# A change to a kernel

A Trainium2 kernel in raw Bass. Each change is traced through the code before it is run; then its result is given, and at the end why.

## The inputs

From the reference program:

~~~python
kernel_name = 'mk_gps_d1_gnn_r8_4ab911'
~~~

The reference program's inputs, by name, type and shape:

~~~text
x: float32 [1250, 1024]
src: int32 [20000]
dst: int32 [20000]
L0_gnn_W: float32 [1024, 1024]
L0_gnn_a: float32 [1, 2048]
L0_mix_proj_mat: float32 [64, 128]
L0_mix_wq: float32 [1024, 1024]
L0_mix_bq: float32 [1024]
L0_mix_wk: float32 [1024, 1024]
L0_mix_bk: float32 [1024]
L0_mix_wv: float32 [1024, 1024]
L0_mix_bv: float32 [1024]
L0_mix_wo: float32 [1024, 1024]
L0_mix_bo: float32 [1024]
L0_mix_ln1_g: float32 [1024]
L0_mix_ln1_b: float32 [1024]
L0_mix_w1: float32 [1024, 512]
L0_mix_b1: float32 [512]
L0_mix_w2: float32 [512, 1024]
L0_mix_b2: float32 [1024]
L0_mix_ln2_g: float32 [1024]
L0_mix_ln2_b: float32 [1024]
L0_ffn_w_gate: float32 [512, 1024]
L0_ffn_w_up: float32 [512, 1024]
L0_ffn_w_down: float32 [1024, 512]
~~~

## The kernel

This version passes the check below. Parts that the changes do not touch are left out, as marked.

~~~python
from contextlib import ExitStack
import concourse.bass as bass
import numpy as np
from concourse import mybir
ALU = mybir.AluOpType
ACT = mybir.ActivationFunctionType
AX = mybir.AxisListType
F32 = mybir.dt.float32
F32R = mybir.dt.float32r
BF16 = mybir.dt.bfloat16
FP16 = mybir.dt.float16
I32 = mybir.dt.int32
U16 = mybir.dt.uint16
N, D = 1250, 1024
E = 20000
T = 125
NT = N // T
T16 = T // 16 * 16
MOVED = 32
HALF_D = NT // 2
HALF = HALF_D * T
K8 = D // 128
# ... lines 23 to 25 left out
PARTS_OF_S = 2
S_PART = -(-N // PARTS_OF_S)
S_WIDTH = 628
WINDOWS = NT * PARTS_OF_S
# ... lines 30 to 35 left out
LN_EPS = 1e-5
# ... lines 37 to 48 left out
class Place:
    def __init__(self, nc, base, size):
        self.nc, self.at, self.end = nc, base, base + size
    def put(self, name, shape, dt):
        tensor = self.nc.alloc_sbuf_tensor_at(name, shape, dt, offset=self.at)
        self.at += (int(np.prod(shape[1:])) * SIZES[dt] + 31) // 32 * 32
        assert self.at <= self.end, name
# ... lines 56 to 109 left out
def count_and_second_norm(core):
    nc, inp = core.nc, core.inp
    x2_hi, x2_lo = core.x2_hi, core.x2_lo
    with ExitStack() as ctx:
# ... lines 114 to 121 left out
        iota_k = over_lo.put("iota_k", [T, WINDOWS, 128], FP16)
        tab = over_lo.put("tab", [WINDOWS, 3, CHUNKS], F32)
        hit = over_lo.put("hit", [WINDOWS, 3, CHUNKS], F32)
        row2 = over_lo.put("row2", [WINDOWS, 2, CHUNKS], F32)
        span = over_keys.put("span", [WINDOWS, 4], F32)
        span_i = over_keys.put("span_i", [1, 2, WINDOWS], I32)
        hot_s = over_lo.put("hot_s", [T, HOT, S_WIDTH], BF16)
        hot_k = over_keys.put("hot_k", [T, HOT, 128], BF16)
        zeros = over_keys.put("zeros", [T, T], BF16)
        zero_rows = over_keys.put("zero_rows", [T, 420], BF16)
        junk = over_lo.put("junk", [T, D], BF16)
        x2 = over_lo.put("x2_rows", [128, 2, K8, T], F32)
        minus_half = core.minus_half
        mean_sq = over_keys.put("mean_square", [T, NT], F32)
        var2 = over_keys.put("var2", [T, NT], F32)
        p_w = core.psum[:, 0:3]
        p_t = core.psum[:, 2:4]
        p_cnt = core.psum[:, 4:8].rearrange("p (t b) n -> p t b n", t=TURNS)
        p_ends = p_t[:, 0, :]
        p_bound = p_t[:, 1, :]
        p_span = p_t[:, 1, 4 * EDGE_ROWS:]
        p_cols = p_t[:, 1, :]
        s_edges = core.sem("edges_loaded")
        s_efl = core.sem("edges_as_floats")
        s_prep = core.sem("identity_zeroed")
        s_ident = core.ident_ready
        s_iota = core.sem("iotas_written")
        s_split = core.sem("edges_split_into_keys")
        s_pad = core.sem("ends_padded")
        s_tr = core.sem("edge_transposes_done")
        s_ends = core.sem("edge_tables_ready")
        s_step = core.sem("span_step")
        s_spant = core.sem("spans_transposed")
        s_span = core.sem("spans_ready")
        s_hot = core.sem("onehots_ready")
        s_used = core.sem("onehot_slots_free")
        s_zero = core.sem("zero_operands_ready")
        s_tile = core.sem("window_counted")
        s_kept = core.sem("counts_kept")
        s_cst = core.counts_stored
        s_x = [core.sem(f"x_row_tile_loaded{i}") for i in range(NT)]
        s_stat = core.sem("first_stat_step")
        s_rstd = core.sem("rstd_step")
        s_half = core.sem("minus_half_ready")
        s_vt = core.sem("vectors_transposed")
        s_gb = core.sem("columns_ready")
        s_z = core.sem("z4_ready")
        s_t = core.sem("z4_transposed")
        s_x2 = core.sem("x2_ready")
        s_hi = core.sem("x2_hi_ready")
        s_lo = core.sem("x2_lo_ready")
        def kept(t):
            return core.x_in[:, 0, t % 2 * 512:t % 2 * 512 + S_WIDTH // 2].bitcast(U16)[:, 0:S_PART]
        def load_span(engine, t, registers):
            engine.reg_load(list(registers), span_i[0:1, :, t:t + 1].rearrange("p a t -> p (a t)"))
# ... lines 177 to 188 stand in the diff
            sp.dma_start(edges_i[:, 0], inp["src"].rearrange("(g c e) -> g c e", g=EDGE_ROWS, c=2)).then_inc(s_edges, 16)
            sp.dma_start(edges_i[:, 1], inp["dst"].rearrange("(g c e) -> g c e", g=EDGE_ROWS, c=2)).then_inc(s_edges, 16)
            for i in range(NT):
                core.move(sp, xr[i], core.x_tiles[i], s_x[i])
            for name in COLUMNS:
                sp.dma_start(core.vectors[COLUMN_AT[name], :], inp[name].rearrange("(k p) -> k p", p=128)
                             ).then_inc(core.vectors_loaded, 16)
            for which in range(3):
                core.load_mix(sp, which, 0)
            for t in range(WINDOWS):
                sp.wait_ge(s_kept, t + 1)
                core.move(sp, core.counts_of_keys[t * T:(t + 1) * T, :], kept(t), s_cst[t % 2])
        @block.gpsimd
        def _(pool):
            pool.memset(core.ident[:], 0.0).then_inc(s_prep, 1)
            pool.wait_ge(s_prep, 1)
            pool.affine_select(out=core.ident[:], in_=core.ident[:], compare_op=ALU.not_equal, fill=1.0,
                               base=0, pattern=[[-1, 128]], channel_multiplier=1).then_inc(s_ident, 1)
            pool.memset(ends[:, CHUNKS:, :], FLT_MAX).then_inc(s_pad, 1)
            pool.iota(tab[:, 0, :], pattern=[[0, CHUNKS]], base=-KEY_SHIFT, channel_multiplier=T,
                      allow_small_or_imprecise_dtypes=True).then_inc(s_iota, 1)
            pool.iota(tab[:, 1, :], pattern=[[0, CHUNKS]], base=T - KEY_SHIFT, channel_multiplier=T,
                      allow_small_or_imprecise_dtypes=True).then_inc(s_iota, 1)
            pool.iota(tab[:, 2, :], pattern=[[1, CHUNKS]], base=-CHUNKS, channel_multiplier=0,
                      allow_small_or_imprecise_dtypes=True).then_inc(s_iota, 1)
            pool.iota(iota_s[:], pattern=[[1, S_WIDTH]], base=0, channel_multiplier=0,
                      allow_small_or_imprecise_dtypes=True).then_inc(s_iota, 1)
            pool.iota(iota_k[:, :, 0:T], pattern=[[T, WINDOWS], [1, T]], base=-KEY_SHIFT, channel_multiplier=0,
                      allow_small_or_imprecise_dtypes=True).then_inc(s_iota, 1)
            pool.memset(zeros[:], 0.0).then_inc(s_zero, 1)
# ... lines 219 to 252 stand in the diff
                col = slice(i, i + 1)
                act.wait_ge(s_x[i], MOVED)
                act.wait_ge(s_stat, 3 * i)
                act.activation(junk[:], xr[i][:], ACT.Identity, accum_out=core.mean[:, col]).then_inc(s_stat, 1)
                act.wait_ge(s_stat, 3 * i + 1)
                act.mul(core.negmean[:, col], core.mean[:, col], -1.0 / D).then_inc(s_stat, 1)
                act.wait_ge(s_stat, 3 * i + 2)
                act.activation(junk[:], xr[i][:], ACT.Square, bias=core.negmean[:, col],
                               accum_out=core.var[:, col]).then_inc(s_stat, 1)
            def keep_counts(t):
                act.wait_ge(s_tile, t + 1)
                if t >= 2:
                    act.wait_ge(s_cst[t % 2], MOVED * (t // 2))
                for n, (a, w) in enumerate(BANK_PIECES):
                    w = min(w, S_PART - a)
                    last = act.activation(kept(t)[:, a:a + w], p_cnt[0:T, t % TURNS, n, 0:w], ACT.Copy)
                last.then_inc(s_kept, 1)
            def normalise(i):
                col = slice(i, i + 1)
                act.activation(xr[i][:], xr[i][:], ACT.Identity, scale=core.ln_scale[:, col],
                               bias=core.ln_shift[:, col]).then_inc(s_z, 1)
            def affine(i):
                if i >= 2:
                    act.wait_ge(s_lo, i - 1)
                for k in range(K8):
                    if k % 4 == 0:
                        act.wait_ge(s_t, 2 * i + k // 4 + 1)
                    g = core.cols[:, COLUMN_AT["L0_mix_ln1_g"].start + k:COLUMN_AT["L0_mix_ln1_g"].start + k + 1]
                    b = core.cols[:, COLUMN_AT["L0_mix_ln1_b"].start + k:COLUMN_AT["L0_mix_ln1_b"].start + k + 1]
                    last = act.activation(x2[:, i % 2, k, :], p_t[:, k // 4, (k % 4) * T:(k % 4 + 1) * T], ACT.Identity,
                                          scale=g, bias=b)
                    if k % 4 == 3:
                        last.then_inc(s_x2, 1)
                act.wait_ge(s_x2, 2 * i + 2)
                act.activation(x2_hi[:, :, i * T:(i + 1) * T], x2[:, i % 2], ACT.Copy).then_inc(s_hi, 1)
            def keep_values(n):
                a, w = THIRDS[n]
                act.wait_ge(core.third_done, n + 1)
                act.activation(core.v_t[:, a:a + w], p_w[:, n, 0:w], ACT.Identity,
                               bias=core.cols[:, COLUMN_AT["L0_mix_bv"].start:COLUMN_AT["L0_mix_bv"].start + 1]).then_inc(core.values_kept, 1)
            for i in range(NT):
                first_stats(i)
            for t in range(FIRST_WINDOWS):
                keep_counts(t)
                if t == 0:
                    for which in range(3):
                        act.wait_ge(core.mix_loaded[which], 16)
                        act.activation(core.mix_hi[which][:], core.mix_in[which][:], ACT.Copy).then_inc(core.mix_hi_ready[which], 1)
            act.wait_ge(s_rstd, RSTD_STEPS)
            for i in range(2):
                normalise(i)
# ... lines 304 to 309 stand in the diff
                if t in VALUES_KEPT:
                    keep_values(VALUES_KEPT[t])
                keep_counts(t)
        @block.vector
        def _(dve):
            dve.wait_ge(s_edges, 32)
            dve.tensor_copy(edges_f[:], edges_i[:]).then_inc(s_efl, 1)
            dve.wait_ge(s_efl, 1)
            sources, keys = edges_f[:, 0], edges_f[:, 1]
            split = [0]
            def split_step(ins):
                split[0] += 1
                ins.then_inc(s_split, 1)
                dve.wait_ge(s_split, split[0])
            split_step(dve.tensor_scalar(part_of_s[:], sources, float(S_PART), float(-KEY_SHIFT), ALU.is_ge, ALU.add))
            for n in range(2, PARTS_OF_S):
                split_step(dve.scalar_tensor_tensor(part_of_s[:], sources, float(n * S_PART), part_of_s[:], ALU.is_ge, ALU.add))
            split_step(dve.scalar_tensor_tensor(keys, keys, float(PARTS_OF_S), part_of_s[:], ALU.mult, ALU.add))
            dve.tensor_reduce(bounds[:, 0, :], keys, AX.X, ALU.min).then_inc(s_efl, 1)
            dve.tensor_reduce(bounds[:, 1, :], keys, AX.X, ALU.max).then_inc(s_efl, 1)
            split_step(dve.scalar_tensor_tensor(sources, part_of_s[:], float(-S_PART), sources, ALU.mult, ALU.add))
            split_step(dve.tensor_scalar(sources, sources, float(-S_PART * KEY_SHIFT), None, ALU.add))
            dve.wait_ge(s_tr, 1)
            dve.tensor_copy(row2[:].rearrange("p a (g c) -> p a g c", c=2),
                            p_bound[0:WINDOWS, 0:4 * EDGE_ROWS].rearrange("p (a c g) -> p a g c", a=2, c=2)).then_inc(s_ends, 1)
            dve.wait_ge(s_pad, 1)
            for a in range(2):
                dve.tensor_copy(ends[:, 0:CHUNKS, a:a + 1].rearrange("p (g c) a -> p g (c a)", c=2),
                                p_ends[0:T, 2 * a * EDGE_ROWS:(2 * a + 2) * EDGE_ROWS].rearrange("p (c g) -> p g c", c=2)
                                ).then_inc(s_ends, 1)
            dve.wait_ge(s_ends, 3)
            dve.wait_ge(s_iota, 3)
            step = [0]
            def chain(ins):
                step[0] += 1
                ins.then_inc(s_step, 1)
                dve.wait_ge(s_step, step[0])
            chain(dve.tensor_tensor(hit[:, 0], row2[:, 0], tab[:, 1], ALU.is_lt))
            chain(dve.tensor_tensor(hit[:, 1], row2[:, 1], tab[:, 0], ALU.is_ge))
            chain(dve.tensor_tensor(hit[:, 0], hit[:, 0], hit[:, 1], ALU.mult))
            chain(dve.tensor_tensor(hit[:, 1], hit[:, 0], tab[:, 2], ALU.mult))
            chain(dve.tensor_reduce(span[:, 0:1], hit[:, 1], AX.X, ALU.min))
            chain(dve.tensor_scalar(span[:, 0:1], span[:, 0:1], float(CHUNKS), float(CHUNKS - 1), ALU.add, ALU.min))
            chain(dve.tensor_scalar(hit[:, 2], tab[:, 2], float(CHUNKS + 1), None, ALU.add))
            chain(dve.tensor_tensor(hit[:, 1], hit[:, 0], hit[:, 2], ALU.mult))
            chain(dve.tensor_reduce(span[:, 2:3], hit[:, 1], AX.X, ALU.max))
            chain(dve.tensor_scalar(span[:, 3:4], span[:, 0:1], 1.0, None, ALU.add))
            chain(dve.tensor_tensor(span[:, 1:2], span[:, 2:3], span[:, 3:4], ALU.max))
            dve.wait_ge(s_spant, 1)
            dve.tensor_copy(span_i[:], p_span[0:1, 0:2 * WINDOWS].rearrange("p (a t) -> p a t", a=2)).then_inc(s_span, 1)
            dve.wait_ge(s_span, 1)
            dve.wait_ge(s_iota, 5)
            def keep_lo(i):
                dve.wait_ge(s_hi, i + 1)
                cols = slice(i * T, (i + 1) * T)
# ... lines 365 to 369 left out
            with dve.register("chunks_done") as done, dve.register("first_chunk0") as r0, dve.register("past_chunk0") as r1, \
# ... lines 371 to 374 left out
                def window_onehots(t):
                    first, past = groups_of(dve, spans[t % 2])
                    if t + 1 < WINDOWS:
                        load_span(dve, t + 1, spans[(t + 1) % 2])
                    with dve.Fori(first, past, HOT) as g:
                        before = dve.snap(done, min_val=0, max_val=WINDOWS * (CHUNKS + HOT))
                        for j in range(HOT):
                            dve.wait_ge(s_used, before + j + 1)
                            at = bass.ds(g + j, 1)
                            dve.tensor_scalar(hot_s[:, j, :], iota_s[:], ends[:, at, 0:1].rearrange("p a b -> p (a b)"), None,
                                              ALU.is_equal)
                            dve.tensor_scalar(hot_k[:, j, 0:T], iota_k[:, t, 0:T], ends[:, at, 1:2].rearrange("p a b -> p (a b)"),
# ... lines 387 to 392 left out
                for t in range(2, WINDOWS):
                    if t == 3:
                        mix_low(VALUE)
                    if t == KEYS_LOW:
                        mix_low(KEY)
                    for i in AFTER[t - 2]:
# ... lines 399 to 401 left out
        def _(pe):
# ... lines 403 to 405 left out
            for a in range(2):
                for c in range(2):
                    pe.matmul(p_bound[0:WINDOWS, (2 * a + c) * EDGE_ROWS:(2 * a + c + 1) * EDGE_ROWS],
                              bounds[:, a, c:c + 1].to_broadcast([EDGE_ROWS, WINDOWS]), ident[0:EDGE_ROWS, 0:EDGE_ROWS],
# ... lines 410 to 418 left out
            for a in range(2):
                last = pe.transpose(p_span[0:1, a * WINDOWS:(a + 1) * WINDOWS], span[:, a:a + 1], ident[0:WINDOWS, 0:WINDOWS])
# ... lines 421 to 423 left out
            def transposes(i):
                pe.wait_ge(s_z, i + 1)
                if i == 0:
                    pe.wait_ge(s_gb, 1)
                for half in range(2):
                    if i:
                        pe.wait_ge(s_x2, 2 * i - 1 + half)
                    for n in range(4):
                        k = 4 * half + n
                        last = pe.transpose(p_t[:, half, n * T:(n + 1) * T], xr[i][:, k * 128:(k + 1) * 128], ident[0:T, 0:T])
                    last.then_inc(s_t, 1)
            def first_run(run, first, past):
                which, n = (VALUE, KEY)[run // 3], run % 3
                a, w = THIRDS[n]
                if first == 0:
                    pe.wait_ge(core.mix_lo_ready[which], 1)
                    if which == VALUE:
                        pe.wait_ge(s_lo, (a + w - 1) // T + 1)
                        if n == 2:
                            pe.wait_ge(s_x2, 2 * NT)
                    else:
                        pe.wait_ge(core.values_kept, n + 1)
                hi, lo = core.mix_hi[which], core.mix_lo[which]
                for k in range(first, past):
                    for m, (left, right) in enumerate(((lo, x2_hi), (hi, x2_lo), (hi, x2_hi))):
                        last = pe.matmul(p_w[:, n, 0:w], left[:, k, :], right[:, k, a:a + w],
                                         start=(k == 0 and m == 0), stop=(k == K8 - 1 and m == 2))
                if past == K8:
                    last.then_inc(core.third_done, 1)
            with pe.register("chunks_done") as done, pe.register("first_chunk0") as r0, pe.register("past_chunk0") as r1, \
                    pe.register("first_chunk1") as r2, pe.register("past_chunk1") as r3:
                spans = [(r0, r1), (r2, r3)]
                pe.reg_mov(done, 0)
                load_span(pe, 0, spans[0])
                def count_window(t):
                    if t >= TURNS:
                        pe.wait_ge(s_kept, t - TURNS + 1)
                    for n, (a, w) in enumerate(BANK_PIECES):
                        pe.matmul(p_cnt[0:T, t % TURNS, n, 0:w], zeros[:], zero_rows[:, 0:w], start=True, stop=False)
                    first, past = groups_of(pe, spans[t % 2])
                    if t + 1 < WINDOWS:
                        load_span(pe, t + 1, spans[(t + 1) % 2])
                    with pe.Fori(first, past, HOT):
                        before = pe.snap(done, min_val=0, max_val=WINDOWS * (CHUNKS + HOT))
                        for j in range(HOT):
                            pe.wait_ge(s_hot, before + j + 1)
                            for n, (a, w) in enumerate(BANK_PIECES):
                                last = pe.matmul(p_cnt[0:T, t % TURNS, n, 0:w], hot_k[:, j, 0:T], hot_s[:, j, a:a + w], start=False, stop=False)
                            last.then_inc(s_used, 1)
                        pe.reg_add(done, done, HOT)
                    for n, (a, w) in enumerate(BANK_PIECES):
                        last = pe.matmul(p_cnt[0:T, t % TURNS, n, 0:w], zeros[:], zero_rows[:, 0:w], start=False, stop=True)
                    last.then_inc(s_tile, 1)
                count_window(0)
                pe.wait_ge(core.vectors_loaded, 16 * len(COLUMNS))
                pe.transpose(p_cols[:, 0:COLUMN_COUNT], core.vectors[:], ident[0:COLUMN_COUNT, 0:COLUMN_COUNT]).then_inc(s_vt, 1)
                for t in range(1, WINDOWS):
                    count_window(t)
                    for i in AFTER.get(t, ()):
                        transposes(i)
                    for part in RUNS.get(t, ()):
                        first_run(*part)
def attend_over_edges(core):
    nc, inp = core.nc, core.inp
    h_hi, h_lo = core.h_hi, core.h_lo
    SLOTS = 3
    with ExitStack() as ctx:
        place = Place(nc, core.attend_at, core.last_piece_at - core.attend_at)
        b2 = place.put("b2", [T, D], F32)
        al_all = core.attn_t[0:T]
        counts = core.counts
        odd = [place.put(name, [T, NT, T], dt) for name, dt in (("z1", F32), ("a_hi1", F32R), ("a_lo1", F32R))]
        x_in = core.x_in
        low = place.put("low", [T, 3, H_COLS], F32)
        high = place.put("high", [T, 3, H_COLS], F32)
        gnn = core.keys_place().put("gnn", [T, 2, D], F32)
        rsum = place.put("rsum", [T, 2], F32)
        p_o = core.psum[:, 0:6].rearrange("p (a b) n -> p a b n", a=2)
        last_h = core.last_h_of(core.psum)
        AL_AT = [None] + [(6 + (i - 1) // 4, (i - 1) % 4) if i < NT - 1 else (3, 0) for i in range(1, NT)]
        def kept_in(kind, i, first, past):
            if i % 2:
                return odd[kind][:, first:past].rearrange("p d s -> p (d s)")
            whole = core.first_weights[kind][:, :, 0:HALF]
            return whole[:, 1, (first - HALF_D) * T:(past - HALF_D) * T] if first else whole
        def like(i, first, ap):
            if i % 2 or first:
                return ap.rearrange("p d s -> p (d s)")
            return ap.rearrange("p (h d) s -> p h (d s)", h=2)
        def stationary(kind, i, d):
            if i % 2:
                return odd[kind][:, d, :]
            return core.first_weights[kind][:, d // HALF_D, d % HALF_D * T:(d % HALF_D + 1) * T]
        s_hhi9 = core.sem("last_h_hi_kept")
        s_dots9 = core.sem("last_dot_products_done")
        s_h9 = core.sem("last_h_lo_kept")
        s_al = core.sem("al_spread_in_psum")
        s_alk = core.sem("al_spread_kept")
        s_cnt = [core.sem(f"counts_loaded{i}") for i in range(SLOTS)]
        s_z = core.sem("scores_ready")
        s_y = core.sem("leaky_ready")
        s_e = core.sem("edge_exp_ready")
        s_a = core.sem("edge_weights_ready")
        s_ahi = core.sem("a_hi_ready")
        s_alo = core.sem("a_lo_ready")
        s_o = core.sem("attended_in_psum")
        s_rs = core.sem("row_sum_step")
        s_m = core.sem("below_zero_ready")
        s_em = core.sem("below_zero_exp")
        s_hp = core.sem("above_zero_ready")
        s_elu = core.sem("elu_ready")
# ... lines 535 to 537 left out
        PARTS = [(0, HALF_D, NT - 1), (0, NT - 1, NT)] + [(i, 0, NT) for i in range(1, NT)]
# ... lines 539 to 633 left out
        def _(dve):
            def scores(n):
# ... lines 636 to 643 left out
                here = kept_in(0, i, first, past)
                al = al_all[:, i * T:(i + 1) * T]
                if i % 2 or first:
                    dve.tensor_tensor(here.rearrange("p (d s) -> p d s", d=w), al.rearrange("p (a s) -> p a s", a=1).to_broadcast([T, w, T]),
                                      core.ar[:, first:past].rearrange("p (d a) -> p d a", a=1).to_broadcast([T, w, T]),
                                      ALU.add).then_inc(s_z, 1)
                else:
                    shape = [T, 2, HALF_D, T]
                    dve.tensor_tensor(here.rearrange("p h (d s) -> p h d s", d=HALF_D),
# ... lines 653 to 656 left out
                dve.scalar_tensor_tensor(here, here, SLOPE, here, ALU.mult, ALU.max).then_inc(s_y, 1)
            def weights(n):
                i, first, past = PARTS[n]
                here = kept_in(0, i, first, past)
                dve.wait_ge(s_e, n + 1)
                wait_counts(dve, i)
                dve.scalar_tensor_tensor(here, here, FLT_MAX, like(i, first, counts[:, i % SLOTS, first:past]), ALU.min, ALU.mult
# ... lines 664 to 709 left out
        def _(pe):
            def third(i, n, ds):
                cols = slice(n * H_COLS, (n + 1) * H_COLS)
# ... lines 713 to 729 left out
            third(0, 0, range(HALF_D))
            third(0, 1, range(HALF_D))
            pe.wait_ge(s_dots9, 2)
            for i in range(1, NT):
                bank, at = AL_AT[i]
                last = pe.matmul(core.psum[0:T, bank, at * T:(at + 1) * T], core.al[:, i:i + 1].to_broadcast([T, T]),
                                 core.ident[0:T, 0:T], start=True, stop=True)
            last.then_inc(s_al, 1)
            third(0, 2, range(HALF_D))
# ... lines 739 to 746 left out
COLUMN_AT = {name: slice(n * K8, n * K8 + (FF // 128 if name == "L0_mix_b1" else K8)) for n, name in enumerate(COLUMNS)}
COLUMN_COUNT = COLUMN_AT["L0_mix_b1"].stop
STEPS = 5
CHUNK = 2 * T
V_GROUPS = [(0, 3), (3, 3), (6, 4)]
def linear_attention_and_node_features(core):
    nc, inp = core.nc, core.inp
    x2_hi, x2_lo = core.x2_hi, core.x2_lo
    with ExitStack() as ctx:
# ... lines 756 to 759 left out
        early_lo.at += (4 * N + 31) // 32 * 32
# ... lines 761 to 786 left out
        TERNARY_AT = {5: range(0, 3), 6: range(3, 6), 7: range(6, 9), 8: range(9, 12)}
        TURNS_AT = ((0, 1), (0, 6), (1, 3))
# ... lines 789 to 791 left out
        xt = [[over_values.put(f"xt_{half}{i}", [128, K8, T], F32R) for half in ("hi", "lo")] for i in range(2)]
        xt_hi, xt_lo = [[pair[half] for pair in xt] for half in range(2)]
# ... lines 794 to 898 left out
        def _(sp):
# ... lines 900 to 902 left out
            for p in range(2):
                sp.wait_ge(core.counts_stored[p], MOVED * WINDOWS // 2)
# ... lines 905 to 947 left out
        def _(pool):
# ... lines 949 to 963 left out
            for n, half in enumerate((proj_lo, proj_hi)):
                pool.tensor_tensor(proj_both[:, n], f32(half[:, 0]), f32(half[:, 1]), ALU.add).then_inc(s_prep, 1)
# ... lines 966 to 1004 left out
        def _(act):
# ... lines 1006 to 1008 left out
            def keep_run(which, j, n):
# ... lines 1010 to 1012 left out
                if which == QUERY:
                    for h in range(2):
                        head = slice(h * DH, (h + 1) * DH)
# ... lines 1016 to 1056 left out
            def keep_attention(j, c):
                act.wait_ge(s_at, STEPS * j + c + 1)
                for h in range(2):
                    head = slice(h * DH, (h + 1) * DH)
                    last = act.activation(attn_t[head, c * CHUNK:(c + 1) * CHUNK], p_at(c)[head, h * CHUNK:(h + 1) * CHUNK], ACT.Copy)
                last.then_inc(s_atc, 1)
            def normalise(i):
                core.wait_x(act, i, i % 2)
                col = slice(i, i + 1)
                act.activation(x_in[:, i % 2, :], x_in[:, i % 2, :], ACT.Identity, scale=core.rstd[:, col],
                               bias=core.xn_shift[:, col]).then_inc(s_xn, 1)
# ... lines 1068 to 1214 left out
        def _(dve):
            def keep_run(which, j, n):
                a, w = THIRDS[n]
                dve.wait_ge(s_kqhi, 6 * j + (3 if which == QUERY else 0) + n + 1)
                if which == QUERY:
                    for h in range(2):
                        head, other = slice(h * DH, (h + 1) * DH), slice((1 - h) * DH, (2 - h) * DH)
# ... lines 1222 to 1241 left out
            def add_attention(j, c):
                dve.wait_ge(s_atc, STEPS * j + c + 1)
                for h in range(2):
                    head, other = slice(h * DH, (h + 1) * DH), slice((1 - h) * DH, (2 - h) * DH)
                    here = attn_t[head, c * CHUNK:(c + 1) * CHUNK]
                    last = dve.tensor_tensor(here, here, p_at(c)[other, h * CHUNK:(h + 1) * CHUNK], ALU.add)
# ... lines 1248 to 1386 left out
            dve.tensor_tensor(zf.rearrange("p (d s) -> p d s", d=HALF_D),
                              core.attn_t[0:T, 0:T].rearrange("p (a s) -> p a s", a=1).to_broadcast([T, HALF_D, T]),
                              core.ar[:, 0:HALF_D].rearrange("p (d a) -> p d a", a=1).to_broadcast([T, HALF_D, T]),
# ... lines 1390 to 1394 left out
            dve.scalar_tensor_tensor(zf, zf, FLT_MAX, core.counts[:, 0, 0:HALF_D].rearrange("p d s -> p (d s)"), ALU.min,
# ... lines 1396 to 1399 left out
        def _(pe):
# ... lines 1401 to 1414 left out
            def key_run(j, n, first=0, past=K8):
                if first == 0:
                    pe.wait_ge(s_vt, 3 * j + n + 1)
                product(KEY, j, n, first, past)
# ... lines 1419 to 1422 left out
            def transpose_v(j, group):
# ... lines 1424 to 1426 left out
                for i in range(count):
                    tile = slice((first + i) * T, (first + i + 1) * T)
# ... lines 1429 to 1436 left out
            def key_phases(j, k):
                pe.wait_ge(s_klo, 3 * j + (2 * T * (k + 1) - 1) // 417 + 1)
                slot_free(pe, s_part, j, k)
                for i in range(2):
                    tile = slice((2 * k + i) * T, (2 * k + i + 1) * T)
# ... lines 1442 to 1483 left out
            def transposes(i):
                pe.wait_ge(s_xn, i + 1)
                if i == 0:
                    pe.wait_ge(s_klo, 3 * PAIRS)
                    pe.wait_ge(s_trlo, 4 * LAST_PAIR + 3)
                elif i == 2:
                    pe.wait_ge(s_part, done(LAST_PAIR, 2 * STEPS - 1))
                else:
                    pe.wait_ge(s_tlo, i)
                for k in range(K8):
                    last = pe.transpose(p_xt(i)[:, k // 4, (k % 4) * T:(k % 4 + 1) * T], x_in[:, i % 2, k * 128:(k + 1) * 128],
                                        core.ident[0:T, 0:T])
                last.then_inc(s_xt, 1)
            def matmuls(i, n, k):
                for m, (left, right) in enumerate(((xt_lo, gnn_w_hi), (xt_hi, gnn_w_lo), (xt_hi, gnn_w_hi))):
                    last = pe.matmul(p_h(i)[:, n, :], left[i % 2][:, k, :], right[:, k, n * 512:(n + 1) * 512],
                                     start=(k == 0 and m == 0), stop=(k == K8 - 1 and m == 2))
                return last
            def first_products(i, ks):
                if ks[0] == 0:
                    pe.wait_ge(s_tlo, i + 1)
                    if i == 0:
                        pe.wait_ge(s_qlo, 3 * LAST_PAIR + 2)
                    elif i == 1:
                        pe.wait_ge(s_qlo, 3 * LAST_PAIR + 3)
                        pe.wait_ge(s_kvs, 2 * PAIRS)
                    else:
                        pe.wait_ge(s_hdone, i - 1)
                for k in ks:
                    if i == 0:
                        lows_done(pe, k)
                    for n in range(2):
                        last = matmuls(i, n, k)
                if ks[-1] == K8 - 1:
                    last.then_inc(s_h, 1)
            def total_of_magnitudes():
                pe.wait_ge(s_mag, PIECES)
                pe.wait_ge(s_ones, 4)
                pe.wait_ge(s_atk, STEPS * PAIRS)
                pe.matmul(p_tot[:, 0:PIECES], ones, mag[:], start=True, stop=True).then_inc(s_tot, 1)
            def products(i):
                pe.wait_ge(s_tlo, i + 1)
                pe.wait_ge(s_hdone, i - 1)
                at = dict(zip(TURNS_AT, TERNARY_AT.get(i - 1, ())))
                for n in range(2):
                    for k in range(K8):
                        if (n, k) in at:
                            turn(at[n, k])
                        if (i, n, k) == (5, 0, 1):
                            total_of_magnitudes()
                        last = matmuls(i, n, k)
                last.then_inc(s_h, 1)
            def turn(n):
                if n == 0:
                    pe.wait_ge(s_ib, 1)
                pe.wait_ge(s_tern, 2 * n + 2)
                pe.wait_ge(s_wk, n)
                for b in range(8):
                    at = b if n < 8 else b % 2 * 4 + b // 2
# ... lines 1543 to 1551 stand in the diff
            key_run(0, 2, 0, half)
            transpose_v(0, 2)
            key_phases(0, 1)
            key_run(0, 2, half, K8)
            with pe.Fori(0, PAIRS - 1) as j:
                for k in range(STEPS):
                    if k + 2 < STEPS:
                        key_phases(j, k + 2)
                    else:
                        query_phases(j, k + 2)
                    if k < 3:
                        query_run(j, k)
                    else:
                        value_run(j + 1, k - 3)
                    accumulate_kv(j, k)
                query_phases(j, 7)
                value_run(j + 1, 2, 0, 2)
                transpose_kv(j)
                value_run(j + 1, 2, 2, K8)
                attend(j, 5)
                for k in (6, 7):
                    query_phases(j, k + 2)
                    key_run(j + 1, k - 6)
                    transpose_v(j + 1, k - 6)
                    attend(j, k)
                key_phases(j + 1, 0)
                key_run(j + 1, 2, 0, half)
                transpose_v(j + 1, 2)
                attend(j, 8)
                key_phases(j + 1, 1)
                key_run(j + 1, 2, half, K8)
                attend(j, 9)
            j = LAST_PAIR
            key_phases(j, 2)
            query_run(j, 0)
            transposes(0)
            accumulate_kv(j, 0)
            key_phases(j, 3)
            query_run(j, 1, 0, half)
            transposes(1)
            query_run(j, 1, half, K8)
            accumulate_kv(j, 1)
            key_phases(j, 4)
            pe.wait_ge(s_tlo, 2)
            query_run(j, 2, 0, half)
            query_phases(j, 5)
            query_run(j, 2, half, K8)
            accumulate_kv(j, 2)
            first_products(0, (0, 1))
            accumulate_kv(j, 3)
            query_phases(j, 6)
            first_products(0, (2, 3))
# ... lines 1604 to 1613 left out
            first_products(1, range(0, half))
            attend(j, 7)
            transposes(2)
            first_products(1, range(half, K8))
            attend(j, 8)
            first_products(2, range(0, half))
            attend(j, 9)
            transposes(3)
            first_products(2, range(half, K8))
# ... lines 1623 to 1629 left out
def project_attention(core):
# ... lines 1631 to 1635 left out
    with ExitStack() as ctx:
# ... lines 1637 to 1640 left out
        core.wo_parts = lambda k: (core.wo_first[:, 0], core.wo_first[:, 1]) if k == 0 else (w_rest[:, 0, k - 1], w_rest[:, 1, k - 1])
# ... lines 1642 to 1680 left out
        s_stat = core.sem("x1_stat_step")
# ... lines 1682 to 1704 left out
        def _(act):
# ... lines 1706 to 1709 left out
            def normalise(i):
                act.wait_ge(s_step, RSTD_STEPS * (i + 1))
                act.activation(z[:, i], x1[:, i, :], ACT.Identity, scale=core.rstd2[:, i:i + 1],
                               bias=core.ln_shift[:, i:i + 1]).then_inc(s_z, 1)
            def residual(i):
                core.wait_x(act, i, i % 2)
                act.activation(xn[:, i % 2], x_in[:, i % 2], ACT.Identity, scale=core.rstd[:, i:i + 1],
                               bias=core.xn_shift[:, i:i + 1]).then_inc(s_xn, 1)
# ... lines 1718 to 1723 left out
            def stats(i):
                col = slice(i, i + 1)
                act.wait_ge(s_x1, i + 1)
                act.mul(core.negmean[:, col], core.mean[:, col], -1.0 / D).then_inc(s_stat, 1)
                act.wait_ge(s_stat, 2 * i + 1)
                act.activation(junk[:], x1[:, i, :], ACT.Square, bias=core.negmean[:, col],
                               accum_out=core.var[:, col]).then_inc(s_stat, 1)
# ... lines 1731 to 1758 left out
        def _(pool):
# ... lines 1760 to 1767 left out
            pool.wait_ge(s_stat, 2)
            row_rstd(core, pool, s_step, 0, 0, small)
            for i in range(2, NT):
                add_bias(i)
                pool.wait_ge(s_stat, 2 * i)
                row_rstd(core, pool, s_step, RSTD_STEPS * (i - 1), i - 1, small)
            pool.wait_ge(s_step, RSTD_STEPS * (NT - 1))
        @block.vector
        def _(dve):
            def keep_zt_lo(i):
                dve.wait_ge(s_zthi, i + 1)
                cols = slice(i * T, (i + 1) * T)
# ... lines 1780 to 1848 left out
            def transposes(i):
                pe.wait_ge(s_z, i + 1)
                for k in range(K8):
                    last = pe.transpose(p_z[i][:, k // 4, (k % 4) * T:(k % 4 + 1) * T], z[:, i, k * 128:(k + 1) * 128], core.ident[0:T, 0:T])
                last.then_inc(core.first_transposed, 1)
# ... lines 1854 to 1859 left out
RSTD_STEPS = 6
def row_rstd(core, pool, s_step, at, i, small):
    col = slice(i, i + 1)
    var, rough, square = small[:, 0:1], small[:, 1:2], small[:, 2:3]
    pool.wait_ge(s_step, at)
    pool.tensor_scalar(var, core.var[:, col], 1.0 / D, LN_EPS, ALU.mult, ALU.add).then_inc(s_step, 1)
    pool.wait_ge(s_step, at + 1)
    pool.tensor_tensor(rough, var, core.minus_half[:, col], ALU.pow).then_inc(s_step, 1)
    pool.wait_ge(s_step, at + 2)
    pool.tensor_scalar(square, rough, rough, var, ALU.mult, ALU.mult).then_inc(s_step, 1)
    pool.wait_ge(s_step, at + 3)
    pool.tensor_scalar(square, square, -0.5, 1.5, ALU.mult, ALU.add).then_inc(s_step, 1)
    pool.wait_ge(s_step, at + 4)
    pool.tensor_tensor(core.rstd2[:, col], rough, square, ALU.mult).then_inc(s_step, 1)
    pool.wait_ge(s_step, at + 5)
    pool.tensor_tensor(core.ln_shift[:, col], core.negmean[:, col], core.rstd2[:, col], ALU.mult).then_inc(s_step, 1)
def feed_forward_and_quantised(core):
# ... lines 1877 to 1880 left out
    with ExitStack() as ctx:
# ... lines 1882 to 1933 left out
        s_stat = core.sem("y_stat_step")
# ... lines 1935 to 1985 left out
        def _(pool):
            pool.wait_ge(s_stat9, 2)
            row_rstd(core, pool, s_step9, 0, NT - 1, small)
            for c in range(CH):
                for i in (2 * c, 2 * c + 1):
                    pool.wait_ge(s_stat, 2 * i + 2)
                    row_rstd(core, pool, s_step, RSTD_STEPS * i, i, small)
        @block.scalar
        def _(act):
# ... lines 1995 to 1997 left out
            def normalise(i):
                if i >= 4:
                    act.wait_ge(s_t, i - 3)
                if i == NT - 1:
                    act.wait_ge(s_step9, RSTD_STEPS)
                act.activation(z[:, i % 2], rows[:, i, :], ACT.Identity, scale=core.rstd2[:, i:i + 1],
                               bias=core.ln_shift[:, i:i + 1]).then_inc(s_z, 1)
# ... lines 2005 to 2014 left out
            def squares(i, s_stat, at):
                col = slice(i, i + 1)
                act.mul(core.negmean[:, col], core.mean[:, col], -1.0 / D).then_inc(s_stat, 1)
                act.wait_ge(s_stat, at + 1)
                act.activation(junk[:], rows[:, i, :], ACT.Square, bias=core.negmean[:, col],
                               accum_out=core.var[:, col]).then_inc(s_stat, 1)
            def squares_of_y(i):
# ... lines 2022 to 2024 left out
                squares(i, s_stat, 2 * i)
            def normalise8(i):
# ... lines 2027 to 2030 left out
                act.wait_ge(s_step, RSTD_STEPS * (i + 1))
                act.activation(z8[0:T, i % 2], rows[:, i, :], ACT.Identity, scale=core.rstd2[:, i:i + 1],
                               bias=core.ln_shift[:, i:i + 1]).then_inc(s_z8, 1)
# ... lines 2034 to 2126 left out
        def _(dve):
# ... lines 2128 to 2130 left out
            def keep_zt(i):
                dve.wait_ge(s_thi, i + 1 - KEPT)
                cols = slice((i % 2) * T, (i % 2 + 1) * T)
# ... lines 2134 to 2225 left out
        def _(pe):
# ... lines 2227 to 2248 left out
            def outer(i, n):
# ... lines 2250 to 2256 left out
                tile = slice((i % 2) * T, (i % 2 + 1) * T)
# ... lines 2258 to 2360 left out
def gps_layer_kernel(nc, inputs, out):
    with ExitStack() as stack:
        core = Core(nc, stack, inputs, out)
        core.ident = core.keep("ident", [128, 128], F32)
        core.ident_ready = core.sem("ident_ready")
        core.mean = core.keep("row_sums", [T, NT], F32)
        core.negmean = core.keep("neg_means", [T, NT], F32)
        core.var = core.keep("variances", [T, NT], F32)
        core.root = core.keep("roots", [T, NT], F32)
        core.tmp = core.keep("first_rstd", [T, NT], F32)
        core.rstd = core.keep("rstd", [T, NT], F32)
        core.rstd2 = core.keep("rstd2", [T, NT], F32)
        core.ln_scale = core.keep("ln_scale", [T, NT], F32)
        core.ln_shift = core.keep("ln_shift", [T, NT], F32)
        core.xn_shift = core.keep("xn_shift", [T, NT], F32)
        core.gnn_dram = nc.dram_tensor("gnn_dram", (NT, T, D), F32).ap()
        core.counts_dram = nc.dram_tensor("counts_dram", (N, PARTS_OF_S * S_PART), U16).ap()
        core.counts_of_keys = core.counts_dram.rearrange("d (a s) -> (d a) s", a=PARTS_OF_S)
        core.counts_of_sources = core.counts_dram.rearrange("(t p) s -> p t s", p=T)
        core.attn_dram = nc.dram_tensor("attn_dram", (D, N), F32).ap()
        core.ternary_dram = [nc.dram_tensor(f"ternary_dram{n}", (128, FF * D // 128), BF16).ap() for n in range(3)]
        core.ident_b = core.keep("ident_b", [128, 128], BF16)
        core.minus_half = core.keep("minus_half", [T, NT], F32)
        core.c1 = core.keep("hidden_bias", [128, FF // 128], F32)
        core.w_mean = core.keep("w_mean", [128, 3], F32)
        core.w_scale = core.keep("w_scale", [128, 3], F32)
        core.mag = core.keep("magnitude_sums", [128, 12], F32)
        core.al = core.keep("al", [T, NT], F32)
        core.ar = core.keep("ar", [T, NT], F32)
        core.vectors = core.keep("vectors", [COLUMN_COUNT, 128], F32)
        core.vectors_loaded = core.sem("vectors_loaded")
        core.cols = core.keep("columns", [128, COLUMN_COUNT], F32)
        core.counts_stored = [nc.alloc_semaphore(name=f"counts_stored{i}") for i in range(2)]
        core.gnn_stored = [nc.alloc_semaphore(name=f"gnn_stored{i}") for i in range(2)]
        core.ternary_stored = [nc.alloc_semaphore(name=f"ternary_stored{i}") for i in range(2)]
        core.attention_stored = nc.alloc_semaphore(name="attention_stored")
        core.attention_loaded = [nc.alloc_semaphore(name=f"attention_loaded{i}") for i in range(2)]
        core.raw_loaded = [nc.alloc_semaphore(name=f"raw_loaded{i}") for i in range(RAW)]
        core.wo_hi_ready, core.wo_lo_ready, core.at_hi_ready, core.at_lo_ready, core.last_attended, core.first_transposed = (
            nc.alloc_semaphore(name=name) for name in ("wo_hi_ready", "wo_lo_ready", "at_hi_ready", "at_lo_ready",
                                                       "last_tile_attended", "first_z7_transposed"))
        core.mix_loaded, core.mix_hi_ready, core.mix_lo_ready = (
            [nc.alloc_semaphore(name=f"{what}_{n}") for n in "vkq"] for what in ("weights_loaded", "weights_hi", "weights_lo"))
        with ExitStack() as gnn:
            core.attn_t = gnn.enter_context(nc.sbuf_tensor("attn_t", [128, N], F32, side="right"))
# ... lines 2406 to 2460 left out
        core.rows = core.stack.enter_context(nc.sbuf_tensor("rows", [T, NT, D], F32, side="right"))
        core.w1_hi = stack.enter_context(nc.sbuf_tensor("w1_hi", [128, K8, FF], F32R, side="right"))
        core.w1_lo = stack.enter_context(nc.sbuf_tensor("w1_lo", [128, K8, FF], F32R, side="right"))
# ... lines 2464 to 2486 left out
~~~

## The check

Each version is built for the chip and then run in the instruction-level simulator with its race detector on. The run must end, and the outputs must be finite and agree with the reference within bounds. A version can fail by a data race, a semaphore race, a deadlock, NaN or inf, wrong values, a read of memory that it has not written, or a refusal by the build. The simulator fills memory that was never written with NaN and refuses most reads of bytes that still belong to an earlier tile.

## Change 1, to the kernel above

~~~diff
--- before.py
+++ after.py
@@ -177,12 +177,13 @@
         def groups_of(engine, registers):
             return (engine.snap(registers[0], min_val=0, max_val=CHUNKS - 1), engine.snap(registers[1], min_val=1, max_val=CHUNKS))
         RSTD_STEPS = 26
-        AFTER = {w: (w - 2,) if 2 <= w < 2 + NT else () for w in range(WINDOWS)}
-        FIRST_WINDOWS = 2
-        RUNS = {7: ((0, 0, 2),), 8: ((0, 2, 4),), 9: ((0, 4, 6),), 10: ((0, 6, 8),), 11: ((1, 0, 2),), 12: ((1, 2, 5),), 13: ((1, 5, 8),),
-                14: ((2, 0, 3),), 15: ((2, 3, 6),), 16: ((2, 6, 8),), 17: ((3, 0, 2),), 18: ((3, 2, 4),)}
-        VALUES_KEPT = {11: 0, 14: 1, 17: 2}
-        KEYS_LOW = 15
+        AFTER = {w: (w,) if w < NT else () for w in range(WINDOWS)}
+        FIRST_WINDOWS = 1
+        RUNS = {5: ((0, 0, 2),), 6: ((0, 2, 4),), 7: ((0, 4, 6),), 8: ((0, 6, 8),), 9: ((1, 0, 2),), 10: ((1, 2, 5),), 11: ((1, 5, 8),),
+                12: ((2, 0, 3),), 13: ((2, 3, 6),), 14: ((2, 6, 8),), 15: ((3, 0, 2),), 16: ((3, 2, 5),), 17: ((3, 5, 8),),
+                18: ((4, 0, 2),), 19: ((4, 2, 4),)}
+        VALUES_KEPT = {9: 0, 12: 1, 15: 2}
+        KEYS_LOW = 13
         block = ctx.enter_context(nc.Block())
         @block.sync
         def _(sp):
@@ -219,34 +220,37 @@
             pool.memset(zero_rows[:], 0.0).then_inc(s_zero, 1)
             pool.memset(minus_half[:], -0.5).then_inc(s_half, 1)
             pool.wait_ge(s_half, 1)
-            def inverse_root(at, mean_sq, rstd):
-                pool.tensor_tensor(rstd[:], mean_sq[:], minus_half[:], ALU.pow).then_inc(s_rstd, 1)
+            def inverse_root(at, mean_sq, rstd, here):
+                pool.tensor_tensor(rstd[:, here], mean_sq[:, here], minus_half[:, here], ALU.pow).then_inc(s_rstd, 1)
                 pool.wait_ge(s_rstd, at + 1)
                 for n in range(2):
-                    pool.tensor_tensor(core.tmp[:], rstd[:], rstd[:], ALU.mult).then_inc(s_rstd, 1)
+                    pool.tensor_tensor(core.tmp[:, here], rstd[:, here], rstd[:, here], ALU.mult).then_inc(s_rstd, 1)
                     pool.wait_ge(s_rstd, at + 4 * n + 2)
-                    pool.tensor_tensor(core.root[:], core.tmp[:], mean_sq[:], ALU.mult).then_inc(s_rstd, 1)
+                    pool.tensor_tensor(core.root[:, here], core.tmp[:, here], mean_sq[:, here], ALU.mult).then_inc(s_rstd, 1)
                     pool.wait_ge(s_rstd, at + 4 * n + 3)
-                    pool.tensor_scalar(core.tmp[:], core.root[:], -0.5, 1.5, ALU.mult, ALU.add).then_inc(s_rstd, 1)
+                    pool.tensor_scalar(core.tmp[:, here], core.root[:, here], -0.5, 1.5, ALU.mult, ALU.add).then_inc(s_rstd, 1)
                     pool.wait_ge(s_rstd, at + 4 * n + 4)
-                    pool.tensor_tensor(rstd[:], rstd[:], core.tmp[:], ALU.mult).then_inc(s_rstd, 1)
+                    pool.tensor_tensor(rstd[:, here], rstd[:, here], core.tmp[:, here], ALU.mult).then_inc(s_rstd, 1)
                     pool.wait_ge(s_rstd, at + 4 * n + 5)
-            pool.wait_ge(s_stat, 3 * NT)
-            pool.tensor_scalar(core.var[:], core.var[:], 1.0 / D, 0.0, ALU.mult, ALU.add).then_inc(s_rstd, 1)
-            pool.wait_ge(s_rstd, 1)
-            pool.tensor_scalar(mean_sq[:], core.var[:], LN_EPS, 0.0, ALU.add, ALU.add).then_inc(s_rstd, 1)
-            pool.wait_ge(s_rstd, 2)
-            inverse_root(2, mean_sq, core.rstd)
-            pool.tensor_tensor(core.xn_shift[:], core.negmean[:], core.rstd[:], ALU.mult).then_inc(s_rstd, 1)
-            pool.tensor_tensor(var2[:], core.rstd[:], core.rstd[:], ALU.mult).then_inc(s_rstd, 1)
-            pool.wait_ge(s_rstd, 13)
-            pool.tensor_tensor(var2[:], var2[:], core.var[:], ALU.mult).then_inc(s_rstd, 1)
-            pool.wait_ge(s_rstd, 14)
-            pool.tensor_scalar(var2[:], var2[:], LN_EPS, 0.0, ALU.add, ALU.add).then_inc(s_rstd, 1)
-            pool.wait_ge(s_rstd, 15)
-            inverse_root(15, var2, core.rstd2)
-            pool.tensor_tensor(core.ln_scale[:], core.rstd[:], core.rstd2[:], ALU.mult).then_inc(s_rstd, 1)
-            pool.tensor_tensor(core.ln_shift[:], core.xn_shift[:], core.rstd2[:], ALU.mult).then_inc(s_rstd, 1)
+            for half in range(2):
+                here, at = slice(half * HALF_D, (half + 1) * HALF_D), half * RSTD_STEPS
+                pool.wait_ge(s_stat, 3 * HALF_D * (half + 1))
+                pool.tensor_scalar(core.var[:, here], core.var[:, here], 1.0 / D, 0.0, ALU.mult, ALU.add).then_inc(s_rstd, 1)
+                pool.wait_ge(s_rstd, at + 1)
+                pool.tensor_scalar(mean_sq[:, here], core.var[:, here], LN_EPS, 0.0, ALU.add, ALU.add).then_inc(s_rstd, 1)
+                pool.wait_ge(s_rstd, at + 2)
+                inverse_root(at + 2, mean_sq, core.rstd, here)
+                pool.tensor_tensor(core.xn_shift[:, here], core.negmean[:, here], core.rstd[:, here], ALU.mult).then_inc(s_rstd, 1)
+                pool.tensor_tensor(var2[:, here], core.rstd[:, here], core.rstd[:, here], ALU.mult).then_inc(s_rstd, 1)
+                pool.wait_ge(s_rstd, at + 13)
+                pool.tensor_tensor(var2[:, here], var2[:, here], core.var[:, here], ALU.mult).then_inc(s_rstd, 1)
+                pool.wait_ge(s_rstd, at + 14)
+                pool.tensor_scalar(var2[:, here], var2[:, here], LN_EPS, 0.0, ALU.add, ALU.add).then_inc(s_rstd, 1)
+                pool.wait_ge(s_rstd, at + 15)
+                inverse_root(at + 15, var2, core.rstd2, here)
+                pool.tensor_tensor(core.ln_scale[:, here], core.rstd[:, here], core.rstd2[:, here], ALU.mult).then_inc(s_rstd, 1)
+                pool.tensor_tensor(core.ln_shift[:, here], core.xn_shift[:, here], core.rstd2[:, here], ALU.mult).then_inc(s_rstd, 1)
+                pool.wait_ge(s_rstd, at + RSTD_STEPS)
         @block.scalar
         def _(act):
             def first_stats(i):
@@ -304,6 +308,8 @@
             act.wait_ge(s_gb, 1)
             for t in range(FIRST_WINDOWS, WINDOWS):
                 for i in AFTER[t - 1]:
+                    if i + 2 == HALF_D:
+                        act.wait_ge(s_rstd, 2 * RSTD_STEPS)
                     if i + 2 < NT:
                         normalise(i + 2)
                     affine(i)
@@ -1543,9 +1549,8 @@
                     last = pe.transpose(p_wt[:, b, :], ternary[:, n % 3, at * 128:(at + 1) * 128], core.ident_b[:])
                 last.then_inc(s_wt, 1)
             half = K8 // 2
-            key_run(0, 0, half, K8)
             transpose_v(0, 0)
-            key_run(0, 1)
+            key_run(0, 1, half, K8)
             transpose_v(0, 1)
             pe.wait_ge(s_prep, 5)
             key_phases(0, 0)
~~~

### Trace

**Step 1. The hunks.**
- Hunk 1: `AFTER` goes from window w → row tile w-2 to window w → row tile w. `FIRST_WINDOWS` goes from 2 to 1. `RUNS` starts at window 5, completes run 3 and adds half of run 4. `VALUES_KEPT` and `KEYS_LOW` come two windows earlier. It touches the loops of Activation, Vector and TensorE, `p_t` (banks 2, 3), `p_w` (banks 0 to 2), and `s_z`, `s_t`, `s_x2`, `s_hi`, `s_lo`, `core.third_done`.
- Hunk 2: Pool's statistics run in two halves of `HALF_D` = 5 columns, with `s_rstd` ending at 52.
- Hunk 3: Activation waits for `s_rstd` at 52 before `normalise(5)`.
- Hunk 4: `key_run(0, 0, half, K8)` disappears, and `key_run(0, 1)` becomes `key_run(0, 1, half, K8)`.

**Step 2. Constants.** `NT` = 1250 // 125 = 10, `WINDOWS` = 20, `HALF_D` = 5, `K8` = 8. The new `AFTER` is {0: (0,), 1: (1,), ..., 9: (9,), 10: (), ..., 19: ()}. The old one was {2: (0,), ..., 11: (9,)} with both 0 and 1 empty.

**Step 3. Pool's counts.** Per half: `var` is increment 1 and `mean_sq` is 2. `inverse_root(at + 2, ...)` adds 1 + 4·2 = 9, giving 11. `xn_shift` gives 12 and `var2` 13, which `at + 13` matches. The next two steps give 14 and 15, the second root gives 24, and `ln_scale` and `ln_shift` give 26. The closing `pool.wait_ge(s_rstd, at + RSTD_STEPS)` holds the second half back until 26 has arrived, so no increment of half 1 can stand in for one of half 0. The second half ends at 52.

**Step 4. Can Pool's first half meet Activation's statistics?** Pool waits for `s_stat` at 15. Activation's increments are chained by `act.wait_ge(s_stat, 3 * i)` and the two waits after it, so 15 means that tiles 0 to 4 are complete. Pool then rewrites `core.var[:, 0:5]`, while Activation writes columns 5 and up of `mean`, `negmean` and `var`. The bytes are disjoint. The new operands are column slices in SBUF with the same ops, and Pool touches no PSUM here. The slices `[0:5]` and `[5:10]` cover all ten columns.

**Step 5. Activation's readers of the scales.** `act.wait_ge(s_rstd, RSTD_STEPS)` at 26 covers `normalise(0)` and `normalise(1)`. In the loop, t = 1 gives i = 0 and `normalise(2)`, t = 2 gives `normalise(3)`, and t = 3 gives `normalise(4)`, all in half 0. At t = 4, i = 3 and i + 2 = 5 meets the new wait for 52 before `normalise(5)`. The guard sits at the right column.

**Step 6. Which row tiles does each engine visit?**
- Activation: `for t in range(FIRST_WINDOWS, WINDOWS)` with `AFTER[t - 1]` is t = 1 → tile 0, t = 2 → tile 1, ..., t = 10 → tile 9. All ten are visited.
- Vector: `for t in range(2, WINDOWS)` with `AFTER[t - 2]` is t = 2 → tile 0, ..., t = 11 → tile 9. The loop's body is partly left out, but the index reaches all ten.
- TensorE: `for t in range(1, WINDOWS)` with `AFTER.get(t, ())` is t = 1 → tile 1, t = 2 → tile 2, ..., t = 9 → tile 9. Key 0 is never looked up.

Is `transposes(0)` issued anywhere else? Its definition follows left-out lines 421 to 423, and from there to the end of the TensorE body every line is printed. After the definitions come `count_window(0)`, `pe.wait_ge(core.vectors_loaded, ...)`, the transpose into `p_cols`, and the loop from 1. None of them calls `transposes(0)`. Under the old table key 0 was empty, so starting at 1 lost nothing. Now it loses tile 0.

**Step 7. Who needs it?** Activation at t = 1 issues `normalise(2)` and then `affine(0)`. At k = 0 it meets `act.wait_ge(s_t, 2 * i + k // 4 + 1)`, that is `s_t` ≥ 1. The only increment of `s_t` in this section is `last.then_inc(s_t, 1)` inside `transposes`. The first call is now `transposes(1)` at t = 1. It passes `pe.wait_ge(s_z, 2)`, since `normalise(0)` and `normalise(1)` are done. Then `if i: pe.wait_ge(s_x2, 2 * i - 1 + half)` asks for `s_x2` ≥ 1 before any transpose of half 0. `s_x2` is incremented only in `affine`, at k = 3, behind the wait for `s_t` ≥ 1. So TensorE waits on Activation's `s_x2` and Activation waits on TensorE's `s_t`, with both at 0.

**Step 8. Can anything break that cycle?** Each engine's stream blocks at its wait. Vector cannot help: `keep_lo(0)` waits for `s_hi` ≥ 1, which comes at the end of `affine(0)`. SP in its storing loop waits for `s_kept` ≥ 2, but `keep_counts(1)` stands after `affine(0)` in Activation's stream. The cycle depends on no timing.

**Step 9. Is TensorE able to reach it?** `count_window(0)` needs one-hots of window 0 and `s_used` credits that its own matmuls give. `count_window(1)` has t < `TURNS` if `TURNS` is 2: `p_cnt` has four banks split by turns, and `BANK_PIECES` covers 625 columns, which takes two banks. It therefore waits for no kept count. If something stopped it earlier, the result would still be a hang.

**Step 10. The remaining places.** Run 3 is now (3,0,2), (3,2,5), (3,5,8), and run 4 is (4,0,2), (4,2,4). Chunks 0 to 7 and 0 to 3 are covered, and `key_run(0, 1, half, K8)` takes 4 to 7 of run 4. Run 3's finish increments `core.third_done`. What `product` increments and what `keep_run` waits on are left out, so that handover stays open; it lies beyond the hang. Run 2 writes bank 2, shared with `p_t`, and keeps its wait `s_x2` ≥ 20. Run 3 waits for `core.values_kept` ≥ 1 and run 4 for ≥ 2. Those orders hold on the printed lines.

**Step 11. Weighing.** The statistics split is sound. The shifted `AFTER` gives TensorE's loop, which starts at window 1, no turn for tile 0, and `affine(0)` and `transposes(1)` then wait on each other on every schedule. No earlier race appears in the printed lines; overlays whose placement is left out could hold one, but that is only possible, whereas the cycle is certain. The forecast is a deadlock in the first section.

Verdict before the run: it deadlocks (chance of passing: 3 in 100).

### Result

The version deadlocked.

~~~text
DeadlockException: Deadlock detected!
simulate(): machine quiescent with 38 timeline(s) still parked — deadlock:
  core 0 I-132: parked on SemWait { wait: SyncWait { sync_type: semaphore, id: 152, ant_name: Some("counts_kept"), wait_mode: sem_ge_imm, wait_value: Some(2), wait_reg: None }, receive_overhead_ns: 0 }
  core 0 I-2178: parked on SemWait { wait: SyncWait { sync_type: semaphore, id: 170, ant_name: Some("x2_ready"), wait_mode: sem_ge_imm, wait_value: Some(1), wait_reg: None }, receive_overhead_ns: 29 }
  core 0 I-3037: parked on SemWait { wait: SyncWait { sync_type: semaphore, id: 96, ant_name: Some("barrier_Pool_Activation_PE_DVE_SP_gather"), wait_mode: sem_ge_imm, wait_value: Some(4), wait_reg: None }, receive_overhead_ns: 8 }
[cut]
~~~

## Trying a fix

Steps 6 and 7 found this. The printed wait for x2_ready at 1 is that of `transposes(1)`, and counts_kept at 2 is SP's wait behind `keep_counts(1)`. TensorE must issue `transposes(0)` first; doing so after `count_window(1)` lets Vector finish its first two windows.

~~~diff
--- before.py
+++ after.py
@@ -486,5 +486,5 @@
                 for t in range(1, WINDOWS):
                     count_window(t)
-                    for i in AFTER.get(t, ()):
+                    for i in (AFTER[0] if t == 1 else ()) + AFTER.get(t, ()):
                         transposes(i)
                     for part in RUNS.get(t, ()):
~~~

`transposes(0)` raises `s_t` to 2, `affine(0)` then raises `s_x2`, and `transposes(1)` follows; later windows keep one tile each. `s_gb` likely comes from Vector's left-out lines before its loop, so it is no new cycle. The main risk is the second section: run 3 now ends on `core.third_done`, and if `product` increments another semaphore, `keep_run` would lack one count. The shared name makes a common count plausible, so passing is somewhat more likely. Chance of passing: 66 in 100.

The patched version passed the check.

The run confirms that issuing `transposes(0)` cures the hang, and that run 3's handover holds; the patched version was not run on a chip. Tile 0 is transposed after `count_window(1)`, so window 0's turn for it is given up. The place before the loop is another candidate; that it would hold up Vector's first two windows is a guess at left-out lines, which this run does not test. "Later windows keep one tile each" holds for windows 2 to 9.

## Why change 1 failed

The rule comes from the code: a cycle in which each of two semaphores has its only increments behind a wait for the other that is not yet met cannot be left by any schedule. The old table protected these lines: its keys 0 and 1 were empty and tile 0 stood at window 2, inside `for t in range(1, WINDOWS)`, so the bare `count_window(0)` lost nothing. A chip would hang too (not run), since the semaphore waits are the program's own.

The trace in hindsight. Steps 6 to 8 decide the case and hold; to step 7 it should be added that `affine` increments `s_x2` at k = 7 too, behind the wait for `s_t` ≥ 2, which leaves the cycle as it is. Recounted: 26 increments per half, 15 statistics for five tiles, `s_rstd` at 52 before `normalise(5)`. Step 9 took `TURNS` as 2, a left-out value; the failing run parked TensorE at the wait in `transposes(1)`, so it got past `count_window(1)`. The 625 columns of `BANK_PIECES` in step 9 rest on left-out lines too: `min(w, S_PART - a)` in `keep_counts` suggests that the pieces reach past 625, and at `S_WIDTH` = 628 they still take two banks. Step 10 left the handover of run 3 open on left-out lines. The failing run does not settle it; the patched version keeps those tables and passes, which settles it for the simulator. The same holds for the overlay doubt in step 11.

To carry over. When a schedule table gains an entry at a window that used to be empty, check that every engine's loop over that table, with its start index and peeled first trip, still visits that key.
